# Second pass: transposing the next pair's coefficients through a whole PSUM bank shared with the second-axis product, with new waits and step order

A Trainium2 kernel in raw Bass, reviewed for correctness before it was run.

## The reference

~~~python
import numpy as np
import jax
import jax.numpy as jnp
def _softmax(x, axis=-1):
    return jax.nn.softmax(x, axis=axis)
def _gelu(x):
    return jax.nn.gelu(x, approximate=True)
def _silu(x):
    return jax.nn.silu(x)
def _sigmoid(x):
    return jax.nn.sigmoid(x)
def _layernorm(x, axis=-1, eps=1e-5):
    m = jnp.mean(x, axis=axis, keepdims=True)
    v = jnp.var(x, axis=axis, keepdims=True)
    return (x - m) / jnp.sqrt(v + eps)
def _scatter_add(tgt, idx, src, axis=0):
    return tgt.at[idx].add(src)
def _segment_sum(src, seg, n):
    return jax.ops.segment_sum(src, seg, n)
kernel_name = 'mk_conv_preact_d2_conv_nchw64_dcf710'
def setup_inputs(seed: int = 0):
    np.random.seed(seed)
    _w = jnp.asarray
    def _rec_inputs():
        import jax
        import jax.numpy as jnp
        _gk = jax.random.key(seed)
        x = -0.000125 + 0.9999 * jax.random.normal(jax.random.fold_in(_gk, 1), (32, 64, 128, 128), jnp.float32)
        return x
    x = _rec_inputs()
    def _L0_conv_setup():
        import jax, jax.numpy as jnp
        import numpy as np
        def dht_2d(x):
            axes = (2, 3)
            f = jnp.fft.fftn(x, axes=axes)
            ff = jnp.fft.fftn(x[..., ::-1, ::-1], axes=axes)
            result = f.real - ff.imag
            norm = jnp.sqrt(jnp.sum(result * result, axis=axes, keepdims=True))
            safe = jnp.where(norm != 0, norm, 1.0)
            return jnp.where(norm != 0, result / safe, 0.0)
        def idht_2d(X):
            n = X.shape[2] * X.shape[3]
            return dht_2d(X) / n
        def _neg_freq(a):
            return jnp.roll(jnp.flip(a, axis=(-1, -2)), shift=(1, 1), axis=(-1, -2))
        def compl_mul2d(x1, x2):
            x1n = _neg_freq(x1)
            x2n = _neg_freq(x2)
            t1 = jnp.einsum('bixy,ioxy->boxy', x1, x2 + x2n)
            t2 = jnp.einsum('bixy,ioxy->boxy', x1n, x2 - x2n)
            return 0.5 * (t1 + t2)
        key = jax.random.key(seed)
        k1, k2 = jax.random.split(key)
        B, Cin, Cout, H, W, M1, M2 = (32, 64, 64, 128, 128, 20, 20)
        scale = 1.0 / (Cin * Cout)
        x = jax.random.normal(k1, (B, Cin, H, W), dtype=jnp.float32)
        weights1 = scale * jax.random.uniform(k2, (Cin, Cout, M1, M2), dtype=jnp.float32)
        return {'x': x, 'weights1': weights1}
    _L0_conv_all = _L0_conv_setup()
    _L0_conv_in = {k: v for k, v in _L0_conv_all.items() if k in ('weights1', )}
    del _L0_conv_all
    def _L1_conv_setup():
        import jax, jax.numpy as jnp
        import numpy as np
        from jax import lax
        EPS = 1e-08
        def _depthwise_sobel(x):
            c = x.shape[1]
            kx = jnp.array([[-1.0, 0.0, 1.0], [-2.0, 0.0, 2.0], [-1.0, 0.0, 1.0]], dtype=x.dtype)
            ky = jnp.array([[1.0, 2.0, 1.0], [0.0, 0.0, 0.0], [-1.0, -2.0, -1.0]], dtype=x.dtype)
            wx = jnp.tile(kx[None, None], (c, 1, 1, 1))
            wy = jnp.tile(ky[None, None], (c, 1, 1, 1))
            dn = lax.conv_dimension_numbers(x.shape, wx.shape, ('NCHW', 'OIHW', 'NCHW'))
            gx = lax.conv_general_dilated(x, wx, window_strides=(1, 1), padding='SAME', dimension_numbers=dn, feature_group_count=c)
            gy = lax.conv_general_dilated(x, wy, window_strides=(1, 1), padding='SAME', dimension_numbers=dn, feature_group_count=c)
            return jnp.sqrt(gx * gx + gy * gy + EPS)
        key = jax.random.key(seed)
        x = jax.random.normal(key, (16, 64, 256, 256), dtype=jnp.float32)
        return {'x': x}
    _L1_conv_all = _L1_conv_setup()
    _L1_conv_in = {k: v for k, v in _L1_conv_all.items() if k in ()}
    del _L1_conv_all
    return {
        "x": x,
        "L0_conv_weights1": _L0_conv_in["weights1"],
    }
def reference(x, L0_conv_weights1):
    import jax
    import jax.numpy as jnp
    def _L0_conv_ref(x, weights1):
        import jax, jax.numpy as jnp
        import numpy as np
        def dht_2d(x):
            axes = (2, 3)
            f = jnp.fft.fftn(x, axes=axes)
            ff = jnp.fft.fftn(x[..., ::-1, ::-1], axes=axes)
            result = f.real - ff.imag
            norm = jnp.sqrt(jnp.sum(result * result, axis=axes, keepdims=True))
            safe = jnp.where(norm != 0, norm, 1.0)
            return jnp.where(norm != 0, result / safe, 0.0)
        def idht_2d(X):
            n = X.shape[2] * X.shape[3]
            return dht_2d(X) / n
        def _neg_freq(a):
            return jnp.roll(jnp.flip(a, axis=(-1, -2)), shift=(1, 1), axis=(-1, -2))
        def compl_mul2d(x1, x2):
            x1n = _neg_freq(x1)
            x2n = _neg_freq(x2)
            t1 = jnp.einsum('bixy,ioxy->boxy', x1, x2 + x2n)
            t2 = jnp.einsum('bixy,ioxy->boxy', x1n, x2 - x2n)
            return 0.5 * (t1 + t2)
        B, _, H, W = x.shape
        Cout = weights1.shape[1]
        M1, M2 = (weights1.shape[2], weights1.shape[3])
        x_ht = dht_2d(x)
        out_modes = compl_mul2d(x_ht[:, :, :M1, :M2], weights1)
        out_ht = jnp.zeros((B, Cout, H, W), dtype=x.dtype)
        out_ht = out_ht.at[:, :, :M1, :M2].set(out_modes)
        return idht_2d(out_ht)
    def _L1_conv_ref(x):
        import jax, jax.numpy as jnp
        import numpy as np
        from jax import lax
        EPS = 1e-08
        def _depthwise_sobel(x):
            c = x.shape[1]
            kx = jnp.array([[-1.0, 0.0, 1.0], [-2.0, 0.0, 2.0], [-1.0, 0.0, 1.0]], dtype=x.dtype)
            ky = jnp.array([[1.0, 2.0, 1.0], [0.0, 0.0, 0.0], [-1.0, -2.0, -1.0]], dtype=x.dtype)
            wx = jnp.tile(kx[None, None], (c, 1, 1, 1))
            wy = jnp.tile(ky[None, None], (c, 1, 1, 1))
            dn = lax.conv_dimension_numbers(x.shape, wx.shape, ('NCHW', 'OIHW', 'NCHW'))
            gx = lax.conv_general_dilated(x, wx, window_strides=(1, 1), padding='SAME', dimension_numbers=dn, feature_group_count=c)
            gy = lax.conv_general_dilated(x, wy, window_strides=(1, 1), padding='SAME', dimension_numbers=dn, feature_group_count=c)
            return jnp.sqrt(gx * gx + gy * gy + EPS)
        return _depthwise_sobel(x)
    def _gn(v, G=32, eps=1e-5):
        B_, C_, H_, W_ = v.shape
        g = v.reshape(B_, G, C_ // G, H_, W_)
        m = jnp.mean(g, axis=(2, 3, 4), keepdims=True)
        s = jnp.var(g, axis=(2, 3, 4), keepdims=True)
        return ((g - m) / jnp.sqrt(s + eps)).reshape(v.shape)
    def _ln_c(v, eps=1e-6):
        m = jnp.mean(v, axis=1, keepdims=True)
        s = jnp.var(v, axis=1, keepdims=True)
        return (v - m) / jnp.sqrt(s + eps)
    def _ln_t(v, eps=1e-5):
        m = jnp.mean(v, axis=-1, keepdims=True)
        s = jnp.var(v, axis=-1, keepdims=True)
        return (v - m) / jnp.sqrt(s + eps)
    def _to_tokens(v):
        B_, C_, H_, W_ = v.shape
        return v.reshape(B_, C_, H_ * W_).transpose(0, 2, 1)
    def _from_tokens(t, like):
        B_, C_, H_, W_ = like.shape
        return t.transpose(0, 2, 1).reshape(B_, C_, H_, W_)
    x = x + _L0_conv_ref(_gn(x), L0_conv_weights1)
    x = x + _L1_conv_ref(_gn(x))
    return x
_drawn_inputs = setup_inputs
def setup_inputs(seed=0):
    import zlib
    import numpy as np
    out = dict(_drawn_inputs(seed))
    spreads = {}
    factors = {}
    for name, (base, spread) in spreads.items():
        noise = np.random.default_rng([zlib.crc32(name.encode()), seed]).standard_normal(out[name].shape)
        drawn = base * np.exp(spread * noise) if base else spread * noise
        out[name] = jnp.asarray(drawn.astype(out[name].dtype))
    for name, factor in factors.items():
        out[name] = (out[name] * factor).astype(out[name].dtype)
    return out
~~~

## The kernel before

This version failed with a data race:

~~~text
PsumBankConflict: PSUM bank conflict (core 0): Activation READ(v_ps) and the earlier PE WRITE(v_ps) both use PSUM bank 0, partitions 0-31, and nothing orders them: the earlier instruction is PE instruction #4829 and engine Activation is only synchronized with PE instructions through #4825. Two engines may not access one 2048-byte PSUM bank within the same 32-partition quadrant at the same time, reads included and whether or not their bytes overlap (here partitions 0-127 on PE and 0-127 on Activation): the bank is one single-ported RAM per partition and the hardware does not arbitrate. On trn2 the NEFF runs to completion and NRT reports TRAINIUM_NC_ERROR_TYPE_PSUM_COLLISION (NRT_EXEC_COMPLETED_WITH_ERR, code 1004), a colliding read can return corrupted data and a colliding Activation or DVE write is mostly dropped; measured for every pairing of a PE write, an Activation read or write and a DVE read or write in one block, clean across quadrants and across banks. Order the two with a semaphore wait, or put them on different banks. (neuron-cc's scheduler fences such pairs, in a pass concourse does not run; Tile serializes the accesses to each PSUM bank.)
Prior Instruction I-6125 :  PE Matmult out=[dt.float32@v_ps_set+384:[[1024, 128], [1, 128]]] in=[dt.float32@mats_sb_set+896:[[1408, 128], [1, 128]], dt.float32@coef_set+128:[[5248, 128], [1, 128]]] start_tensor_calc=True stop_tensor_calc=True is_transpose=True tile_size=(128, 128) tile_position=(0, 0)  update:S[p2_pe_t]++1
[cut]
~~~

Parts that the change does not touch are left out, as marked.

~~~python
from contextlib import ExitStack
import concourse.bass as bass
import concourse.mybir as mybir
import numpy as np
FP32 = mybir.dt.float32
FP32R = mybir.dt.float32r
ALU = mybir.AluOpType
ACT = mybir.ActivationFunctionType
AX = mybir.AxisListType
B, C, H, W = 32, 64, 128, 128
MODES = 20
NPIX = H * W
PLANES = B * C
TILE = 128
TILES = PLANES // TILE
CHUNK = 16
CHUNKS = TILE // CHUNK
NCHUNK = PLANES // CHUNK
SLOTS = 4
HALF = 8
NB = 2 * MODES + 1
MM = MODES * MODES
SPLIT = 12
OHALF = C // 2
WCH = 8
MGRP = 16
NW = OHALF // WCH
GROUPS = MM // MGRP
BGRP = 4
BATCHES = -(-GROUPS // BGRP)
DVE_SCALED = 9
WIDE = 4
PITCH = 64
TGRP = (NB + 3) // 4
JGRP = 2
JGRPS = -(-NB // JGRP)
COEF_STEPS = 4
STEPS = TILE // HALF
HI_ACT = 7
RIGHT = 66
XSTEPS = SLOTS * CHUNK // HALF
EPS_NORM = 1e-5
EPS_SOBEL = 1e-8
SMALL = ["s1", "diffs", "s2", "mu", "tmp", "arg", "root", "scale", "new1", "new2", "isneg", "ms00", "m2",
         "xy", "var"]
MATS = ["flip", "flip2_neg", "flip_half", "flip2_neghalf", "smooth", "smooth_neg", "diff",
        "ident", "pair", "basis", "ones"]
def load_chunk(eng, buf, x_p, n, sem):
    for h in range(2):
        eng.dma_start(buf[:, HALF * h:HALF * (h + 1), :], x_p[:, bass.ds(n * CHUNK + HALF * h, HALF), :])\
            .then_inc(sem, 16)
def cos_index(j):
    return j
def sin_index(j):
    return MODES + j
def constants():
    n = np.arange(128)
# ... lines 58 to 68 left out
    m["smooth"], m["smooth_neg"], m["diff"] = smooth, -smooth, diff
    m["ident"], m["ones"] = np.eye(128), np.ones((128, 128))
    m["pair"] = np.kron(np.eye(64), np.ones((2, 2)))
    both = np.zeros((128, 128))
    both[0:NB] = basis
    both[64:64 + NB] = basis
    m["basis"] = both
    mats = np.stack([m[k] for k in MATS], 1)
    k2 = np.arange(MODES)
    w = n[:, None]
    second = np.zeros((128, NB, 3, MODES))
    for j in range(MODES + 1):
        late = th * (j + k2[None] * (w + 1))
        c, s = cos_index(j), sin_index(j)
        second[:, c, 0] = -np.sin(th * (k2[None] + 1) * w)
        second[:, c, 1] = np.cos(th * k2[None] * w) - np.sin(late)
        second[:, c, 2] = np.cos(th * k2[None] * w)
        if j:
            second[:, s, 0] = -np.cos(th * (k2[None] + 1) * w)
            second[:, s, 1] = -np.sin(th * k2[None] * w) - np.cos(late)
            second[:, s, 2] = -np.sin(th * k2[None] * w)
    return {"mats": mats.astype(np.float32), "first": np.pad(basis.T, ((0, 0), (0, PITCH - NB))).astype(np.float32),
            "second": second.reshape(128, NB, 3 * MODES).astype(np.float32)}
def build(nc, x, weights, mats_d, first_d, second_d, out):
    x_p = x.rearrange("b c h w -> h (b c) w")
# ... lines 94 to 96 left out
    with keep:
        def sb(ctx, name, shape, dt=FP32):
            return ctx.enter_context(nc.sbuf_tensor(name, shape, dt))
        def ps(ctx, name, shape):
            words = int(np.prod(shape[1:]))
            flat = ctx.enter_context(nc.psum_tensor(name, [128, -(-words // 512) * 512], FP32))
            letters = "abcd"[:len(shape) - 1]
            sizes = dict(zip(letters, shape[1:]))
            return flat[:, 0:words].rearrange(f"p ({' '.join(letters)}) -> p {' '.join(letters)}", **sizes)
        def sem(name):
            return keep.enter_context(nc.semaphore(name))
        mats = sb(keep, "mats_sb", [128, len(MATS), 128])
        first = sb(keep, "first_sb", [128, PITCH])
        xbuf = sb(keep, "xbuf", [128, SLOTS, CHUNK, W])
# ... lines 111 to 115 left out
        x_in = [sem(f"p2_x_in{s}") for s in range(XSTEPS)]
        def mat(name):
            return mats[:, MATS.index(name), :]
        mixing = ExitStack()
        with mixing:
            late = sb(mixing, "late", [128, TILES, MM])
            small = sb(mixing, "small", [128, 20, TILES])
            pass1(nc, sb, ps, sem, mat, x_p, mats, first, xbuf, modes, rows, late, small,
                  mats_d, first_d, second_d)
            mix(nc, sb, ps, sem, mat, w_i, x_p, xbuf, modes, rows, late, small, mean1, corner, mscale, x_in)
        pass2(nc, sb, ps, sem, mat, x_p, out_p, mats, xbuf, modes, rows, corner, mscale, x_in)
def x_of(xbuf, r):
    c, h = divmod(r, 2)
    return xbuf[:, c % SLOTS, HALF * h:HALF * (h + 1), :]
def planes_of(t, r, q):
    return bass.ds((2 * t + q) * TILE + 4 * r, 4)
def load_step(eng, xbuf, x_p, t, r, sem):
    for q in range(2):
        eng.dma_start(x_of(xbuf, r % XSTEPS)[:, 4 * q:4 * q + 4, :], x_p[:, planes_of(t, r, q), :]).then_inc(sem, 16)
def pass1(nc, sb, ps, sem, mat, x_p, mats, first, xbuf, modes, rows, late, small, mats_d, first_d, second_d):
    ctx = ExitStack()
    with ctx:
        second = sb(ctx, "second_sb", [128, NB, 3 * MODES])
        tmodes = sb(ctx, "tmodes", [128, 2, NB, TILE])
        x_hi = sb(ctx, "m_hi", [128, 2, HALF, RIGHT], FP32R)
        x_lo = sb(ctx, "m_lo", [128, 2, HALF, RIGHT], FP32R)
# ... lines 142 to 146 left out
        square = sb(ctx, "square", [128, 2, HALF, W])
        t_ps = [ps(ctx, f"t_ps{g}", [128, HALF, PITCH]) for g in range(2)]
        z_ps = [ps(ctx, f"z_ps{g}", [128, HALF, 64]) for g in range(2)]
        edge_ps = ps(ctx, "edge_ps", [128, 2, TILE, 2])
# ... lines 151 to 173 left out
        HALVES = 2 * CHUNKS
# ... lines 175 to 200 left out
        def _(pool):
            for part in (x_hi, x_lo):
                nc.gpsimd.memset(part[:, :, :, 0:RIGHT:RIGHT - 1].bitcast(FP32), 0.0).then_inc(padded, 1)
            def tile(i, par):
                for k in range(CHUNKS):
                    for g in range(2):
                        pool.wait_ge(hi_ready, i * HALVES + 2 * k + g + 1)
                        nc.gpsimd.tensor_tensor(x_lo[:, g, :, 1:65],
                                                xbuf[:, k % SLOTS, HALF * g:HALF * (g + 1), 64:],
                                                x_hi[:, g, :, 1:65].bitcast(FP32), ALU.subtract).then_inc(lo_ready, 1)
            over_tiles(pool, tile)
        @block.tensor
        def _(pe):
# ... lines 214 to 219 left out
            per_chunk = -(-NB // (CHUNKS - 1))
            def second_axis(i, par, k):
                if k == 0:
                    pe.wait_ge(first_out, (i + 1) * HALVES + 2)
# ... lines 224 to 236 left out
                if k == CHUNKS - 2:
                    mm.then_inc(pe_second, 1)
            def edges(i, par):
                pe.wait_ge(edge_in, (i + 1) * CHUNKS)
                pe.wait_ge(edge_muled, i + 2)
                for a, flip in enumerate(("flip_half", "flip2_neghalf")):
                    mm = nc.tensor.matmul(edge_ps[:, a], mat(flip), edge[:, par, :, :, a],
                                          start=a == 0, stop=True, skip_group_check=True)
                mm.then_inc(pe_edge, 1)
            def tile(i, par):
                for k in range(CHUNKS):
# ... lines 248 to 250 left out
                    for g in range(2):
                        pe.wait_ge(first_out, i * HALVES + 2 * k + g + 1)
                        for p in range(HALF):
                            mm = nc.tensor.matmul(t_ps[g][:, p, :], xs[:, HALF * g + p, :], first[:],
                                                  start=True, stop=True)
                        mm.then_inc(pe_first, 1)
                        if g and not is_first(i) and k < CHUNKS - 1:
                            second_axis(i - 1, 1 - par, k)
                        pe.wait_ge(mirrored, i * HALVES + 2 * k + g + 1)
                        pe.wait_ge(lo_ready, i * HALVES + 2 * k + g + 1)
                        for n, part in enumerate((x_hi, x_lo)):
                            nc.tensor.matmul(z_ps[g][:], flips[:, 0, :], part[:, g, :, 2:66],
                                             start=n == 0, stop=False)
                            mm = nc.tensor.matmul(z_ps[g][:], flips[:, 1, :], part[:, g, :, 0:64],
                                                  start=False, stop=n == 1)
                        mm.then_inc(pe_mirror, 1)
                    if k == 1 and not is_first(i):
                        edges(i - 1, 1 - par)
# ... lines 269 to 271 left out
            for t in range(TILES):
                if t == TILES - 1:
                    pe.wait_ge(tile_done, TILES)
                for a in range(2):
                    mm = nc.tensor.matmul(t_ps[0][:, a, t:t + 1], rows[:, a, t, :], mat("ones")[:, 0:1],
                                          start=True, stop=True, skip_group_check=True)
            mm.then_inc(stats_pe, 1)
            for k in range(CHUNKS - 1):
                second_axis(TILES - 1, 1, k)
        @block.scalar
        def _(act):
# ... lines 283 to 299 left out
            def tile(i, par):
# ... lines 301 to 304 left out
                for k in range(CHUNKS):
                    for g in range(2):
# ... lines 307 to 321 left out
                        nc.scalar.activation(tmodes[:, par, :, p0:p0 + HALF].rearrange("w t p -> w p t"),
                                             t_ps[g][:, :, 0:NB], ACT.Copy).then_inc(first_out, 1)
                if not is_first(i):
                    copy_modes(i - 1)
# ... lines 326 to 328 left out
        def _(dve):
# ... lines 330 to 332 left out
            dve.wait_ge(consts_in, 32)
            nc.vector.tensor_copy(flips[:, 0, :], mat("flip")).then_inc(flips_ready, 1)
            nc.vector.tensor_copy(flips[:, 1, :], mat("flip2_neg")).then_inc(flips_ready, 1)
            def edges(i, par):
                dve.wait_ge(pe_edge, i + 1)
# ... lines 338 to 342 left out
                nc.vector.tensor_reduce(edge_sum[:], edge_prod[:].rearrange("p n b a -> p n (b a)"),
                                        axis=AX.X, op=ALU.add).then_inc(edge_summed, 1)
                dve.wait_ge(edge_summed, i + 1)
                dve.wait_ge(chunk_done, (i + 1) * CHUNKS)
                row = rows[:, 0, bass.ds(i, 1), :]
                nc.vector.tensor_tensor(row, row, edge_sum[:].unsqueeze(1), ALU.add).then_inc(tile_done, 1)
            def tile(i, par):
                for k in range(CHUNKS):
                    slot = k % SLOTS
                    xs = xbuf[:, slot]
                    for g in range(2):
                        dve.wait_ge(squared, i * HALVES + 2 * k + g + 1)
                        p0 = CHUNK * k + HALF * g
                        nc.vector.tensor_reduce(rows[:, 1, bass.ds(i, 1), p0:p0 + HALF], square[:, g],
                                                axis=AX.X, op=ALU.add).then_inc(summed, 1)
                        dve.wait_ge(pe_mirror, i * HALVES + 2 * k + g + 3)
                        nc.vector.tensor_tensor(prod[:, k % 2, HALF * g:HALF * (g + 1), 0:64],
# ... lines 360 to 362 left out
                    nc.vector.tensor_reduce(rows[:, 0, bass.ds(i, 1), CHUNK * k:CHUNK * (k + 1)],
                                            prod[:, k % 2], axis=AX.X, op=ALU.add).then_inc(chunk_done, 1)
                    if k == 2 and not is_first(i):
                        edges(i - 1, 1 - par)
# ... lines 367 to 377 left out
def mix(nc, sb, ps, sem, mat, w_i, x_p, xbuf, modes, rows, late, small, mean1, corner, mscale, x_in):
    ctx = ExitStack()
    with ctx:
# ... lines 381 to 473 left out
        def _(pe):
# ... lines 475 to 479 left out
            for c in range(2):
                pe.wait_ge(w_low_in, (c + 1) * NW * 16)
                pe.wait_ge(w_flipped, (c + 1) * NW)
                for g in range(GROUPS):
                    n = c * GROUPS + g
                    if n >= 4:
                        pe.wait_ge(act_out if n % 2 == 0 else dve_out, n // 2 - 1)
                    for m in range(MGRP):
                        k = g * MGRP + m
                        mm = nc.tensor.matmul(mix_ps[n % 4][OHALF * c:OHALF * (c + 1), m, :],
                                              wmix[:, :, k], xmix[:].rearrange("p t q m -> p (t q) m")[:, :, k],
                                              start=True, stop=True)
                    mm.then_inc(mixed, 1)
            pe.wait_ge(sums_ready, 2)
            n1 = SMALL.index("new1")
# ... lines 495 to 550 left out
        def _(dve):
# ... lines 552 to 556 left out
            V = nc.vector
            s1, diffs, s2, mu, tmp, arg, root, scale, new1, new2, isneg, ms00, m2, xy, var = (
                small[:, n, :] for n in range(len(SMALL)))
            link(V.tensor_copy(s1, modes[:, :, 0]))
            dve.sem_inc(sums_ready, 1)
            dve.wait_ge(paired, 1)
            link(V.tensor_scalar(mu, pair_ps[:, 0, :], 1.0 / (2 * NPIX), None, ALU.mult))
            link(V.scalar_tensor_tensor(modes[:, :, 0], mu, -float(NPIX), s1, ALU.mult, ALU.add))
            link(V.tensor_tensor(arg, s1, modes[:, :, 0], ALU.add))
# ... lines 566 to 568 left out
            def inverse_root(n):
                link(V.tensor_scalar(isneg, arg, 0.0, None, ALU.is_le))
                V.tensor_tensor(arg, arg, isneg, ALU.max).then_inc(root_in, 1)
                dve.wait_ge(rooted, n)
                link(V.reciprocal(scale, root))
                link(V.tensor_scalar(isneg, isneg, -1.0, 1.0, ALU.mult, ALU.add))
                link(V.tensor_tensor(scale, scale, isneg, ALU.mult))
            inverse_root(1)
            dve.sem_inc(scale_ready, 1)
            m = modes[:, 0:DVE_SCALED]
            V.tensor_tensor(m, m, scale[:, 0:DVE_SCALED].unsqueeze(2).to_broadcast([128, DVE_SCALED, MM]), ALU.mult)\
# ... lines 580 to 587 left out
            def reduce_batch(b):
                dve.wait_ge(m_squared, b + 1)
                V.tensor_reduce(partial[:, 0, b, :], batch_view(0, b), axis=AX.X, op=ALU.add)
                dve.wait_ge(m_late, b + 1)
                V.tensor_reduce(partial[:, 1, b, :], batch_view(1, b), axis=AX.X, op=ALU.add)\
                    .then_inc(reduced, 1)
            todo = 0
            for n in range(1, 2 * GROUPS, 2):
                dve.wait_ge(mixed, n + 1)
                for dst, src in mixed_pieces(n):
                    cp = V.tensor_copy(dst, src)
                cp.then_inc(dve_out, 1)
                if todo < BATCHES and n >= batch(todo)[1] + 3:
                    reduce_batch(todo)
                    todo += 1
            for b in range(todo, BATCHES):
                reduce_batch(b)
            dve.wait_ge(reduced, BATCHES)
            link(V.tensor_tensor(tmp, modes[:, :, 0], modes[:, :, 0], ALU.mult))
            link(V.tensor_reduce(m2, partial[:, 0].rearrange("p b t -> p t b"), axis=AX.X, op=ALU.add))
            link(V.tensor_reduce(xy, partial[:, 1].rearrange("p b t -> p t b"), axis=AX.X, op=ALU.add))
            link(V.scalar_tensor_tensor(m2, tmp, 0.5, m2, ALU.mult, ALU.add))
            link(V.tensor_copy(arg, m2))
            inverse_root(2)
            V.tensor_copy(mscale[:, 0, :], scale)
            V.tensor_scalar(mscale[:, 1, :], scale, -1.0, None, ALU.mult)
            link(V.tensor_tensor(ms00, modes[:, :, 0], scale, ALU.mult))
            link(V.tensor_tensor(xy, xy, scale, ALU.mult))
# ... lines 616 to 619 left out
            link(V.scalar_tensor_tensor(new2, m2, float(NPIX), new2, ALU.mult, ALU.add))
            dve.sem_inc(sums_ready, 1)
            dve.wait_ge(paired, 2)
            link(V.tensor_scalar(mean1[:], pair_ps[:, 0, :], 1.0 / (2 * NPIX), None, ALU.mult))
            link(V.tensor_tensor(tmp, mean1[:], mean1[:], ALU.mult))
            link(V.scalar_tensor_tensor(var, pair_ps[:, 1, :], 1.0 / (2 * NPIX), tmp, ALU.mult, ALU.subtract))
            link(V.tensor_scalar(var, var, 0.0, EPS_NORM, ALU.max, ALU.add))
            link(V.reciprocal(var, var))
            link(V.tensor_tensor(corner[:], ms00, mean1[:], ALU.subtract))
            for n in range(2 * TILES // WIDE):
                t0 = n * WIDE % TILES
                value = (var if n * WIDE < TILES else mean1[:])[:, t0:t0 + WIDE]
                if n >= 2:
                    dve.wait_ge(widened, n - 1)
                V.tensor_tensor(diag[:, n % 2], mat("ident").unsqueeze(1).to_broadcast([128, WIDE, 128]),
                                value.unsqueeze(2).to_broadcast([128, WIDE, 128]), ALU.mult)\
                    .then_inc(diag_ready, 1)
def pass2(nc, sb, ps, sem, mat, x_p, out_p, mats, xbuf, modes, rows, corner, mscale, x_in):
    ctx = ExitStack()
    with ctx:
        coef = sb(ctx, "coef", [128, NB, 2, PITCH])
        coef_t = sb(ctx, "coef_t", [128, 2, TILE, PITCH])
        v_sb = sb(ctx, "v_sb", [128, 2, HALF // 2, W])
        u_hi = sb(ctx, "u_hi", [128, 2, HALF, W + 2], FP32R)
        u_lo = sb(ctx, "u_lo", [128, 2, HALF, W + 2], FP32R)
        stencil = sb(ctx, "stencil", [128, 4, 128], FP32R)
        grad = sb(ctx, "grad", [128, 2, 2, 512])
        eps = sb(ctx, "eps", [128, 1])
        v_ps = ps(ctx, "v_ps", [128, 2, 2 + JGRP, W])
        y_ps = ps(ctx, "y_ps", [128, 2, HALF // 2, W])
        g_ps = [ps(ctx, f"g_ps{h}", [128, 2, 4, W]) for h in range(2)]
        tile0_ps = [g_ps[0][:, 0], g_ps[0][:, 1], g_ps[1][:, 0], g_ps[1][:, 1], y_ps[:, 0], y_ps[:, 1]]
        stored = [sem(f"p2_stored{s}") for s in range(XSTEPS)]
        setup = sem("p2_setup")
        cleared = sem("p2_cleared")
        coef_zero = sem("p2_coef_zero")
        tile0_out = sem("p2_tile0_out")
        tile0_act = sem("p2_tile0_act")
        coef_main = sem("p2_coef_main")
        coef_ready = sem("p2_coef_ready")
        pe_t0 = sem("p2_pe_t0")
        pe_t = sem("p2_pe_t")
        coef_out = sem("p2_coef_out")
        pe_v = sem("p2_pe_v")
        v_out = sem("p2_v_out")
        pe_y = sem("p2_pe_y")
        centred = sem("p2_centred")
        hi_ready = sem("p2_hi_ready")
        lo_ready = sem("p2_lo_ready")
        pe_grad = sem("p2_pe_grad")
        squared = sem("p2_squared")
        added = sem("p2_added")
        rooted = sem("p2_rooted")
        finished = sem("p2_finished")
        PERIOD = 2 * STEPS
        PAIRS = TILES // 2
        ALL = TILES * STEPS
        block = ctx.enter_context(nc.Block())
        def over_steps(eng, step):
            step(0, 0)
            with eng.Fori(0, ALL // PERIOD - 1) as i:
                for r in range(1, PERIOD + 1):
                    step(i, r)
            for r in range(1, PERIOD):
                step(ALL // PERIOD - 1, r)
        def at(i, r):
            return i * PERIOD + r
        def before(i, r, n):
            return isinstance(i, int) and at(i, r) < n
        def beyond(i, r):
            return isinstance(i, int) and at(i, r) >= ALL
        def pair_of(i, r):
            return i + r // PERIOD
        def group_planes(i, r, q, k):
            return ((i + r // PERIOD) * 2 + q) * TILE + r % PERIOD * 4 + 2 * k
        @block.sync
        def _(sp):
            def store(t, r):
                done = sp.snap(t * PERIOD + r + 1)
                sp.wait_ge(finished, done)
                for q in range(2):
                    sp.dma_start(out_p[:, planes_of(t, r, q), :], x_of(xbuf, r % XSTEPS)[:, 4 * q:4 * q + 4, :])\
                        .then_inc(stored[r % XSTEPS], 16)
            def load_next(t, r):
                count = sp.snap((t * (PERIOD // XSTEPS) + r // XSTEPS + 1) * 32)
                sp.wait_ge(stored[r % XSTEPS], count)
                u = r + XSTEPS
                load_step(sp, xbuf, x_p, t + u // PERIOD, u % PERIOD, x_in[r % XSTEPS])
            with sp.Fori(0, PAIRS - 1) as t:
                for r in range(PERIOD):
                    store(t, r)
                    load_next(t, r)
            for r in range(PERIOD):
                store(PAIRS - 1, r)
                if r + XSTEPS < PERIOD:
                    load_next(PAIRS - 1, r)
            for slot in range(XSTEPS):
                sp.wait_ge(stored[slot], ALL // XSTEPS * 32)
        @block.gpsimd
        def _(pool):
            for par in range(2):
                nc.gpsimd.memset(coef_t[:, par, :, NB:PITCH], 0.0).then_inc(cleared, 1)
            for part in (u_hi, u_lo):
                nc.gpsimd.memset(part[:, :, :, 0:W + 2:W + 1].bitcast(FP32), 0.0).then_inc(cleared, 1)
            def low(i, r):
                pool.wait_ge(hi_ready, at(i, r) + 1)
                if not before(i, r, 2):
                    pool.wait_ge(pe_grad, at(i, r) * 2 - 2)
                nc.gpsimd.tensor_tensor(u_lo[:, r % 2, :, 1:W + 1], x_of(xbuf, r),
                                        u_hi[:, r % 2, :, 1:W + 1].bitcast(FP32), ALU.subtract)\
                    .then_inc(lo_ready, 1)
            def step(i, r):
                if not beyond(i, r + 1):
                    low(i, r + 1)
            low(0, 0)
            over_steps(pool, step)
        @block.tensor
        def _(pe):
            def transposes(i, r, g):
                t = pair_of(i, r) + 1
                if g == 0:
                    pe.wait_ge(coef_ready, t + 1)
                pe.wait_ge(coef_out, t * JGRPS + max(g - 1, 0))
                for j in range(JGRP * g, min(JGRP * (g + 1), NB)):
                    mm = nc.tensor.transpose(v_ps[:, g % 2, 2 + j - JGRP * g, :],
                                             coef[:, j].rearrange("p q k -> p (q k)"), mat("ident"))
                mm.then_inc(pe_t, 1)
            def second_axis(i, r):
                if r % PERIOD == 0:
                    pe.wait_ge(coef_out, (pair_of(i, r) + 1) * JGRPS)
                if not before(i, r, 1):
                    pe.wait_ge(v_out, at(i, r))
                for m in range(2):
                    p0 = r % PERIOD * 4 + 2 * m
                    for q in range(2):
                        k = slice(64 * q, 64 * q + NB)
                        mm = nc.tensor.matmul(
                            v_ps[:, q, m, :],
                            coef_t[k, r // PERIOD % 2, p0:p0 + 2, :].rearrange("k p j -> k (p j)"),
                            mat("basis")[k, :], start=True, stop=True)
                mm.then_inc(pe_v, 1)
            def first_axis(i, r):
                pe.wait_ge(v_out, at(i, r) + 1)
                if not before(i, r, 1):
                    pe.wait_ge(centred, at(i, r))
                for e in range(2):
                    k = slice(64 * e, 64 * e + NB)
                    mm = nc.tensor.matmul(y_ps[:, e], mat("basis")[k, :], v_sb[k, r % 2], start=True, stop=True)
                mm.then_inc(pe_y, 1)
            def sobel(i, r):
                pe.wait_ge(lo_ready, at(i, r) + 1)
                SMOOTH, SMOOTH_NEG, DIFF, DIFF_TWICE = range(4)
                taps = [[(SMOOTH_NEG, 0), (SMOOTH, 2)], [(DIFF, 0), (DIFF_TWICE, 1), (DIFF, 2)]]
                for h in range(2):
                    if not before(i, r, 1):
                        pe.wait_ge(added, at(i, r) * 2 + h - 1)
                    for axis in range(2):
                        todo = [(u, m, o) for m, o in taps[axis] for u in (u_hi, u_lo)]
                        for n, (u, m, o) in enumerate(todo):
                            mm = nc.tensor.matmul(g_ps[h][:, axis], stencil[:, m, :],
                                                  u[:, r % 2, 4 * h:4 * h + 4, o:o + W],
                                                  start=n == 0, stop=n == len(todo) - 1)
                    mm.then_inc(pe_grad, 1)
            pe.wait_ge(coef_ready, 1)
            for g in range(TGRP):
                if g >= len(tile0_ps):
                    pe.wait_ge((tile0_out, tile0_act)[g % 2], (g - len(tile0_ps)) // 2 + 1)
                for j in range(4 * g, min(4 * g + 4, NB)):
                    mm = nc.tensor.transpose(tile0_ps[g % len(tile0_ps)][:, j - 4 * g, :],
                                             coef[:, j].rearrange("p q k -> p (q k)"), mat("ident"))
                mm.then_inc(pe_t0, 1)
            second_axis(0, 0)
            second_axis(0, 1)
            pe.wait_ge(setup, 1)
            pe.wait_ge(cleared, 4)
            first_axis(0, 0)
            second_axis(0, 2)
            first_axis(0, 1)
            def step(i, r):
                s = r % PERIOD
                if not beyond(i, r + 3):
                    second_axis(i, r + 3)
                if not beyond(i, r + 2):
                    first_axis(i, r + 2)
                if 0 <= s - COEF_STEPS - 1 < JGRPS and not beyond(i, r - s + PERIOD):
                    transposes(i, r, s - COEF_STEPS - 1)
                sobel(i, r)
            over_steps(pe, step)
        @block.scalar
        def _(act):
            def high(i, r):
                act.wait_ge(centred, at(i, r) + 1)
                if not before(i, r, 2):
                    act.wait_ge(pe_grad, at(i, r) * 2 - 2)
                nc.scalar.activation(u_hi[:, r % 2, :, 1:W + 1], x_of(xbuf, r), ACT.Copy).then_inc(hi_ready, 1)
            def copy_v(i, r):
                act.wait_ge(pe_v, at(i, r) + 1)
                if not before(i, r, 2):
                    act.wait_ge(pe_y, at(i, r) - 1)
                nc.scalar.activation(v_sb[:, r % 2].rearrange("p (q m) w -> p q m w", q=2), v_ps[:, :, 0:2],
                                     ACT.Copy).then_inc(v_out, 1)
            def squares(i, r, h):
                act.wait_ge(pe_grad, at(i, r) * 2 + h + 1)
                if not before(i, r, 2):
                    act.wait_ge(finished, at(i, r) - 1)
                nc.scalar.activation(grad[:, r % 2, h], g_ps[h][:, 0].rearrange("p n w -> p (n w)"), ACT.Square)
                across = g_ps[h][:, 1].rearrange("p n w -> p (n w)")
                nc.scalar.activation(across, across, ACT.Square).then_inc(squared, 1)
            def roots(i, r, h):
                act.wait_ge(added, at(i, r) * 2 + h + 1)
                inv_var = rows[:, 0].rearrange("p t n -> p (t n)")
                for k in range(2):
# ... lines 832 to 834 left out
                a.then_inc(rooted, 1)
            for g in range(1, TGRP, 2):
                act.wait_ge(pe_t0, g + 1)
                n = min(4, NB - 4 * g)
                nc.scalar.activation(coef_t[:, 0, :, 4 * g:4 * g + n].rearrange("k p j -> k j p"),
                                     tile0_ps[g % len(tile0_ps)][:, 0:n, :], ACT.Copy).then_inc(tile0_act, 1)
            act.wait_ge(setup, 1)
            for u in range(3):
                copy_v(0, u)
            high(0, 0)
            def step(i, r):
                if not beyond(i, r + 1):
                    high(i, r + 1)
                if not beyond(i, r + 3):
                    copy_v(i, r + 3)
                if not before(i, r, 1):
                    roots(i, r - 1, 0)
                    roots(i, r - 1, 1)
                squares(i, r, 0)
                squares(i, r, 1)
            over_steps(act, step)
            roots(ALL // PERIOD - 1, PERIOD - 1, 0)
            roots(ALL // PERIOD - 1, PERIOD - 1, 1)
        @block.vector
        def _(dve):
            V = nc.vector
            def copy_coef(i, r, g):
                t = pair_of(i, r) + 1
                n = min(JGRP, NB - JGRP * g)
                dve.wait_ge(pe_t, (t - 1) * JGRPS + g + 1)
                V.tensor_copy(coef_t[:, (r // PERIOD + 1) % 2, :, JGRP * g:JGRP * g + n].rearrange("k p j -> k j p"),
                              v_ps[:, g % 2, 2:2 + n, :]).then_inc(coef_out, 1)
            def centre(i, r):
                dve.wait_ge(pe_y, at(i, r) + 1)
                dve.wait_ge(x_in[r % XSTEPS], (i * (PERIOD // XSTEPS) + r // XSTEPS + 1) * 32)
                xs = x_of(xbuf, r).rearrange("p (k q) w -> p q k w", q=2)
                V.tensor_tensor(xs, xs, y_ps[:], ALU.add).then_inc(centred, 1)
            def add(i, r, h):
                dve.wait_ge(squared, at(i, r) * 2 + h + 1)
                f = grad[:, r % 2, h]
                V.tensor_tensor(f, f, g_ps[h][:, 1].rearrange("p n w -> p (n w)"), ALU.add).then_inc(added, 1)
            def coefficients(t, part, q):
                n = MODES
                m = modes[:, bass.ds(2 * t + q, 1), :].rearrange("p t (a b) -> p (t a) b", b=n)
                c0, c1, s1 = slice(0, n), slice(1, n + 1), slice(n + 1, 2 * n + 1)
                plus, minus = (mscale[:, a, bass.ds(2 * t + q, 1)] for a in range(2))
                if part == 0:
                    V.tensor_scalar(coef[:, c0, q, c0], m, plus, None, ALU.mult).then_inc(coef_main, 1)
                elif part == 1:
                    V.tensor_scalar(coef[:, n + 1:2 * n, q, n + 1:2 * n], m[:, 1:, 1:], minus, None, ALU.mult)
                elif part == 2:
                    V.tensor_scalar(coef[:, s1, q, c1], m, minus, None, ALU.mult)
                else:
                    V.tensor_scalar(coef[:, c1, q, s1], m, minus, None, ALU.mult)
                    if q == 1:
                        dve.wait_ge(coef_main, t * 2 + 2)
                        V.tensor_copy(coef[:, 0, :, 0], corner[:, bass.ds(2 * t, 2)]).then_inc(coef_ready, 1)
            def finish(i, r, h):
                mean = rows[:, 1].rearrange("p t n -> p (t n)")
                dve.wait_ge(rooted, at(i, r) * 2 + h + 1)
                for k in range(2):
                    xs = x_of(xbuf, r)[:, 4 * h + 2 * k:4 * h + 2 * k + 2, :].rearrange("p n w -> p (n w)")
                    v = V.scalar_tensor_tensor(
                        xs, xs, mean[:, bass.ds(group_planes(i, r, h, k), 1)],
                        grad[:, r % 2, h, 256 * k:256 * (k + 1)], ALU.add, ALU.add)
                if h == 1:
                    v.then_inc(finished, 1)
            V.memset(coef[:], 0.0).then_inc(coef_zero, 1)
            dve.wait_ge(coef_zero, 1)
            for part in range(4):
                for q in range(2):
                    coefficients(0, part, q)
            for n, m in enumerate(("smooth", "smooth_neg", "diff")):
                V.tensor_copy(stencil[:, n, :], mat(m))
            V.tensor_scalar(stencil[:, 3, :], mat("diff"), 2.0, None, ALU.mult)
            V.memset(eps[:], EPS_SOBEL).then_inc(setup, 1)
            for g in range(0, TGRP, 2):
                dve.wait_ge(pe_t0, g + 1)
                n = min(4, NB - 4 * g)
                V.tensor_copy(coef_t[:, 0, :, 4 * g:4 * g + n].rearrange("k p j -> k j p"),
                              tile0_ps[g % len(tile0_ps)][:, 0:n, :]).then_inc(tile0_out, 1)
            dve.wait_ge(cleared, 4)
            dve.wait_ge(tile0_act, TGRP // 2)
            dve.wait_ge(tile0_out, TGRP - TGRP // 2)
            dve.sem_inc(coef_out, JGRPS)
            centre(0, 0)
            centre(0, 1)
            def step(i, r):
                s = r % PERIOD
                if not before(i, r, 1):
                    add(i, r - 1, 1)
                if not beyond(i, r + 2):
                    centre(i, r + 2)
                if 1 <= s <= COEF_STEPS and not beyond(i, r - s + PERIOD):
                    for part in range(4 // COEF_STEPS * (s - 1), 4 // COEF_STEPS * s):
                        for q in range(2):
                            coefficients(pair_of(i, r) + 1, part, q)
                if 0 <= s - COEF_STEPS - 1 < JGRPS and not beyond(i, r - s + PERIOD):
                    copy_coef(i, r, s - COEF_STEPS - 1)
                if not before(i, r, 1):
                    finish(i, r - 1, 0)
                add(i, r, 0)
                if not before(i, r, 1):
                    finish(i, r - 1, 1)
            over_steps(dve, step)
            add(ALL // PERIOD - 1, PERIOD - 1, 1)
            finish(ALL // PERIOD - 1, PERIOD - 1, 0)
            finish(ALL // PERIOD - 1, PERIOD - 1, 1)
def kernel(x, L0_conv_weights1):
    import concourse.bacc as bacc
    from concourse.bass_utils import run_bass_kernel_spmd
    nc = bacc.Bacc("TRN2", target_bir_lowering=False, num_devices=1)
    arrays = {"x": np.ascontiguousarray(x), "weights": np.ascontiguousarray(L0_conv_weights1), **constants()}
    aps = {k: nc.dram_tensor(k, v.shape, mybir.dt.from_np(v.dtype), kind="ExternalInput").ap()
           for k, v in arrays.items()}
    out = nc.dram_tensor("out", (B, C, H, W), FP32, kind="ExternalOutput").ap()
    build(nc, aps["x"], aps["weights"], aps["mats"], aps["first"], aps["second"], out)
    r = run_bass_kernel_spmd(nc, [arrays], core_ids=[0])
    return r.results[0]["out"]
~~~

## The change

The second pass must transpose the next pair's 41 coefficient planes while the current pair is processed, although all eight PSUM banks are taken. This version borrows all of `v_ps` bank 0 as `t_ps` between the copy-out of one second-axis product and the start of the next, and moves four planes per group in 11 groups. PE waits on `v_out` before it transposes into the bank, and on `coef_out` before the next second-axis product writes there. `sobel` is split by half, so that the transposes run between the halves and the Vector copy follows `add(i, r, 0)`.

~~~diff
--- before.py
+++ after.py
@@ -31,10 +31,8 @@
 DVE_SCALED = 9
 WIDE = 4
 PITCH = 64
 TGRP = (NB + 3) // 4
-JGRP = 2
-JGRPS = -(-NB // JGRP)
 COEF_STEPS = 4
 STEPS = TILE // HALF
 HI_ACT = 7
 RIGHT = 66
@@ -644,9 +642,10 @@
         u_lo = sb(ctx, "u_lo", [128, 2, HALF, W + 2], FP32R)
         stencil = sb(ctx, "stencil", [128, 4, 128], FP32R)
         grad = sb(ctx, "grad", [128, 2, 2, 512])
         eps = sb(ctx, "eps", [128, 1])
-        v_ps = ps(ctx, "v_ps", [128, 2, 2 + JGRP, W])
+        v_ps = ps(ctx, "v_ps", [128, 2, 4, W])
+        t_ps = v_ps[:, 0]
         y_ps = ps(ctx, "y_ps", [128, 2, HALF // 2, W])
         g_ps = [ps(ctx, f"g_ps{h}", [128, 2, 4, W]) for h in range(2)]
         tile0_ps = [g_ps[0][:, 0], g_ps[0][:, 1], g_ps[1][:, 0], g_ps[1][:, 1], y_ps[:, 0], y_ps[:, 1]]
         stored = [sem(f"p2_stored{s}") for s in range(XSTEPS)]
@@ -689,8 +688,11 @@
         def beyond(i, r):
             return isinstance(i, int) and at(i, r) >= ALL
         def pair_of(i, r):
             return i + r // PERIOD
+        def group(i, r):
+            g = r % PERIOD - 1 - COEF_STEPS
+            return g if 0 <= g < TGRP and not beyond(i, r - r % PERIOD + PERIOD) else None
         def group_planes(i, r, q, k):
             return ((i + r // PERIOD) * 2 + q) * TILE + r % PERIOD * 4 + 2 * k
         @block.sync
         def _(sp):
@@ -738,16 +740,15 @@
             def transposes(i, r, g):
                 t = pair_of(i, r) + 1
                 if g == 0:
                     pe.wait_ge(coef_ready, t + 1)
-                pe.wait_ge(coef_out, t * JGRPS + max(g - 1, 0))
-                for j in range(JGRP * g, min(JGRP * (g + 1), NB)):
-                    mm = nc.tensor.transpose(v_ps[:, g % 2, 2 + j - JGRP * g, :],
-                                             coef[:, j].rearrange("p q k -> p (q k)"), mat("ident"))
+                pe.wait_ge(v_out, at(i, r) + 4)
+                for j in range(4 * g, min(4 * g + 4, NB)):
+                    mm = nc.tensor.transpose(t_ps[:, j - 4 * g, :], coef[:, j].rearrange("p q k -> p (q k)"), mat("ident"))
                 mm.then_inc(pe_t, 1)
-            def second_axis(i, r):
-                if r % PERIOD == 0:
-                    pe.wait_ge(coef_out, (pair_of(i, r) + 1) * JGRPS)
+            def second_axis(i, r, after_group=None):
+                if after_group is not None:
+                    pe.wait_ge(coef_out, (pair_of(i, r) + 1) * TGRP + after_group + 1)
                 if not before(i, r, 1):
                     pe.wait_ge(v_out, at(i, r))
                 for m in range(2):
                     p0 = r % PERIOD * 4 + 2 * m
@@ -765,22 +766,22 @@
                 for e in range(2):
                     k = slice(64 * e, 64 * e + NB)
                     mm = nc.tensor.matmul(y_ps[:, e], mat("basis")[k, :], v_sb[k, r % 2], start=True, stop=True)
                 mm.then_inc(pe_y, 1)
-            def sobel(i, r):
-                pe.wait_ge(lo_ready, at(i, r) + 1)
+            def sobel(i, r, h):
+                if h == 0:
+                    pe.wait_ge(lo_ready, at(i, r) + 1)
+                if not before(i, r, 1):
+                    pe.wait_ge(added, at(i, r) * 2 + h - 1)
                 SMOOTH, SMOOTH_NEG, DIFF, DIFF_TWICE = range(4)
                 taps = [[(SMOOTH_NEG, 0), (SMOOTH, 2)], [(DIFF, 0), (DIFF_TWICE, 1), (DIFF, 2)]]
-                for h in range(2):
-                    if not before(i, r, 1):
-                        pe.wait_ge(added, at(i, r) * 2 + h - 1)
-                    for axis in range(2):
-                        todo = [(u, m, o) for m, o in taps[axis] for u in (u_hi, u_lo)]
-                        for n, (u, m, o) in enumerate(todo):
-                            mm = nc.tensor.matmul(g_ps[h][:, axis], stencil[:, m, :],
-                                                  u[:, r % 2, 4 * h:4 * h + 4, o:o + W],
-                                                  start=n == 0, stop=n == len(todo) - 1)
-                    mm.then_inc(pe_grad, 1)
+                for axis in range(2):
+                    todo = [(u, m, o) for m, o in taps[axis] for u in (u_hi, u_lo)]
+                    for n, (u, m, o) in enumerate(todo):
+                        mm = nc.tensor.matmul(g_ps[h][:, axis], stencil[:, m, :],
+                                              u[:, r % 2, 4 * h:4 * h + 4, o:o + W],
+                                              start=n == 0, stop=n == len(todo) - 1)
+                mm.then_inc(pe_grad, 1)
             pe.wait_ge(coef_ready, 1)
             for g in range(TGRP):
                 if g >= len(tile0_ps):
                     pe.wait_ge((tile0_out, tile0_act)[g % 2], (g - len(tile0_ps)) // 2 + 1)
@@ -797,14 +798,15 @@
             first_axis(0, 1)
             def step(i, r):
                 s = r % PERIOD
                 if not beyond(i, r + 3):
-                    second_axis(i, r + 3)
+                    second_axis(i, r + 3, group(i, r - 1) if r else None)
                 if not beyond(i, r + 2):
                     first_axis(i, r + 2)
-                if 0 <= s - COEF_STEPS - 1 < JGRPS and not beyond(i, r - s + PERIOD):
-                    transposes(i, r, s - COEF_STEPS - 1)
-                sobel(i, r)
+                sobel(i, r, 0)
+                if group(i, r) is not None:
+                    transposes(i, r, group(i, r))
+                sobel(i, r, 1)
             over_steps(pe, step)
         @block.scalar
         def _(act):
             def high(i, r):
@@ -859,12 +861,12 @@
         def _(dve):
             V = nc.vector
             def copy_coef(i, r, g):
                 t = pair_of(i, r) + 1
-                n = min(JGRP, NB - JGRP * g)
-                dve.wait_ge(pe_t, (t - 1) * JGRPS + g + 1)
-                V.tensor_copy(coef_t[:, (r // PERIOD + 1) % 2, :, JGRP * g:JGRP * g + n].rearrange("k p j -> k j p"),
-                              v_ps[:, g % 2, 2:2 + n, :]).then_inc(coef_out, 1)
+                n = min(4, NB - 4 * g)
+                dve.wait_ge(pe_t, (t - 1) * TGRP + g + 1)
+                V.tensor_copy(coef_t[:, (r // PERIOD + 1) % 2, :, 4 * g:4 * g + n].rearrange("k p j -> k j p"),
+                              t_ps[:, 0:n, :]).then_inc(coef_out, 1)
             def centre(i, r):
                 dve.wait_ge(pe_y, at(i, r) + 1)
                 dve.wait_ge(x_in[r % XSTEPS], (i * (PERIOD // XSTEPS) + r // XSTEPS + 1) * 32)
                 xs = x_of(xbuf, r).rearrange("p (k q) w -> p q k w", q=2)
@@ -915,9 +917,9 @@
                               tile0_ps[g % len(tile0_ps)][:, 0:n, :]).then_inc(tile0_out, 1)
             dve.wait_ge(cleared, 4)
             dve.wait_ge(tile0_act, TGRP // 2)
             dve.wait_ge(tile0_out, TGRP - TGRP // 2)
-            dve.sem_inc(coef_out, JGRPS)
+            dve.sem_inc(coef_out, TGRP)
             centre(0, 0)
             centre(0, 1)
             def step(i, r):
                 s = r % PERIOD
@@ -928,13 +930,13 @@
                 if 1 <= s <= COEF_STEPS and not beyond(i, r - s + PERIOD):
                     for part in range(4 // COEF_STEPS * (s - 1), 4 // COEF_STEPS * s):
                         for q in range(2):
                             coefficients(pair_of(i, r) + 1, part, q)
-                if 0 <= s - COEF_STEPS - 1 < JGRPS and not beyond(i, r - s + PERIOD):
-                    copy_coef(i, r, s - COEF_STEPS - 1)
                 if not before(i, r, 1):
                     finish(i, r - 1, 0)
                 add(i, r, 0)
+                if group(i, r) is not None:
+                    copy_coef(i, r, group(i, r))
                 if not before(i, r, 1):
                     finish(i, r - 1, 1)
             over_steps(dve, step)
             add(ALL // PERIOD - 1, PERIOD - 1, 1)
~~~

## The check

The check is the build for the chip, then a run in the instruction-level simulator with its race detector on. The run must end, and the outputs must be finite and agree with the reference within bounds. The ways it can end:

A. it passes
B. a data race: two accesses to the same memory (SBUF, PSUM or DRAM) that nothing orders, a PSUM bank conflict among them
C. a semaphore race: a wait that different increments can meet, or an increment or clear that is not ordered with a wait and can change what the wait sees
D. deadlock or hang: instructions wait on each other for ever, whether the build finds the cycle, the simulator stops, or the run times out
E. NaN or inf turns up in an output or on the way
F. wrong values: finite, but they differ from the reference by more than the check allows
G. a read of memory that was never written or still holds another tile's data, or an access out of bounds
H. the build refuses the kernel: no space, an operand or instruction that the hardware rules do not allow, or a check of the builder such as low-precision accumulation
I. the chip stops the program with an error

## The review, before the run

**Constants.** `TGRP` = 11, `PERIOD` = 32, `ALL` = 256. `v_ps`, `y_ps` and the two `g_ps` fill all 8 banks. `t_ps` is bank 0.

**Bank 0 inside the loop.**
- PE step r runs `second_axis(r+3)`, then transposes, then at step r+1 `second_axis(r+4)`.
- The transposes wait for `v_out >= at(i, r) + 4`, which is the completion of `copy_v(r+3)`. This orders the ACT read, which raced in the old version.
- The next `second_axis` waits for `coef_out >= (i+1)*11 + g + 1`. The seed is 11, each period adds 11, and group g adds one more, so this is exactly `copy_coef` of group g.
- ACT's next read follows `pe_v`, so ACT and DVE are apart too.
- Bank 1 belongs to PE and ACT only, ordered by `v_out` and `pe_v`.

**Counts.**
- `pe_t` waits for `(t-1)*11 + g + 1`, which is right.
- `group` is active for s = 5..15 and is None in the last pair on both engines.
- Group 10 is awaited at r = 16, well before the next pair's `second_axis` at r = 29.

**Deadlock.** At step r, `copy_v(r+3)` needs only `second_axis(r+3)` and earlier steps. `copy_coef` needs the transposes, which precede `sobel(r, 1)`. No cycle found.

**Reuse of `coef`.** DVE rewrites it only after it has waited for the last transpose. Safe.

**Startup, the least trusted place.**
- The old `second_axis` held `if r % PERIOD == 0: pe.wait_ge(coef_out, ...)`. At `second_axis(0, 0)` this was PE's only wait for tile 0's coefficients.
- DVE raises `coef_out` by `dve.sem_inc(coef_out, TGRP)` only after `cleared`, `tile0_act` and `tile0_out` are complete. That one wait therefore covered Pool, ACT and DVE.
- The new wait exists only when `after_group is not None`. The prologue still calls `second_axis(0, 0)` and `second_axis(0, 1)` without it, and the `v_out` wait is skipped for step 0.
- Before that call PE has waited for `coef_ready >= 1`, `tile0_out >= 3` (groups 0, 2, 4) and `tile0_act >= 2` (groups 1, 3).
- DVE's copies of groups 6, 8, 10 and ACT's of 5, 7, 9 are unordered with PE. Group 10 cannot start before PE's final transpose raises `pe_t0` to 11, and PE goes straight on to the matmul.
- `second_axis(0, 0)` reads `coef_t[k, 0, 0:4, :]` over all 64 columns. The copies write columns 4g..4g+3 of every plane, so the bytes overlap.
- Pool's memset of columns 41..63 is also unordered, because `pe.wait_ge(cleared, 4)` stands after these calls.
- A second hole follows. Group 10 sits in `tile0_ps[4]`, which is `y_ps[:, 0]`. `first_axis(0, 0)` writes that bank after waiting only for `setup`, `cleared` and `v_out`, and DVE raises `setup` before its tile-0 copies. That is a DVE read and a PE write in one bank with no order, which the Trainium skill's PSUM page calls a collision.
- The stale bytes probably hold earlier finite data from the first pass or the mixing, so a race report should precede any NaN report.

**Values, older doubt.** The `coef_t` parity uses `r // PERIOD`. Inside the loop `copy_coef` always writes half 1, while `second_axis` reads half 0 for r < 32 and half 1 only for 32..35. Pairs 1 to 7 would reuse pair 0's coefficients for steps 4..31. The spectral term is tiny, but `corner` also carries the group mean, so this could matter once the races are gone. The change does not touch it.

**Shapes.** Group 10 has n = 1 and slices agree on both sides. The fp32 transposes into a whole bank are legal.

Chances: A 3%, B 89%, C 1%, D 1%, E 1%, F 2%, G 2%, H 1%, I 0%.

Forecast: B.

## The result

The version failed with a data race.

~~~text
RaceCondition: Single-core race (core 0)
READ(coef_t) without proper synchronization with prior op WRITE(coef_t) which is Pool instruction #275, but this READ is only synchronized with Pool instructions through #274.
Prior Instruction I-5440 :  PL Memset out=[dt.float32@coef_t_set+41:[[16384, 128], [64, 128], [1, 23]]] mode=Const constant=0  update:S[p2_cleared]++1
Current Instruction I-5886 :  PE Matmult out=[dt.float32@v_ps_set:[[1024, 128], [1, 128]]] in=[dt.float32@mats_sb_set+1152:[[1408, 41], [1, 128]], dt.float32@coef_t_set:[[16384, 41], [1, 128]]] start_tensor_calc=True stop_tensor_calc=True tile_size=(64, 128) tile_position=(0, 0) 
~~~

## The repair

A later version passed the same check. Against the failing version:

~~~diff
--- before.py
+++ after.py
@@ -783,18 +783,19 @@
                 mm.then_inc(pe_grad, 1)
             pe.wait_ge(coef_ready, 1)
             for g in range(TGRP):
                 if g >= len(tile0_ps):
                     pe.wait_ge((tile0_out, tile0_act)[g % 2], (g - len(tile0_ps)) // 2 + 1)
                 for j in range(4 * g, min(4 * g + 4, NB)):
                     mm = nc.tensor.transpose(tile0_ps[g % len(tile0_ps)][:, j - 4 * g, :],
                                              coef[:, j].rearrange("p q k -> p (q k)"), mat("ident"))
                 mm.then_inc(pe_t0, 1)
+            pe.wait_ge(coef_out, TGRP)
             second_axis(0, 0)
             second_axis(0, 1)
             pe.wait_ge(setup, 1)
             pe.wait_ge(cleared, 4)
             first_axis(0, 0)
             second_axis(0, 2)
             first_axis(0, 1)
             def step(i, r):
                 s = r % PERIOD
~~~

## Why

**Where the message points.** The write is `Memset out=[dt.float32@coef_t_set+41:[[16384, 128], [64, 128], [1, 23]]]`. A partition of `coef_t` holds 2 × 128 × 64 = 16384 words, and the second half would start at 8192. Offset 41 with 23 columns is therefore the `par = 0` trip of `nc.gpsimd.memset(coef_t[:, par, :, NB:PITCH], 0.0)`.

The read is a matmul with moving operand `mats_sb_set+1152`. That is 9 × 128, the matrix `basis`. Its other operand starts at `coef_t` word 0 and takes 128 words on 41 partitions: `q = 0`, `m = 0`, `p0 = 0`, half 0. Only `second_axis(0, 0)` in the prologue reads there. The same step of the next pair has `r = 32` and reads the other half. The 128 words are planes 0 and 1 with all 64 columns, so they include columns 41 to 63.

**What lost the order.** The old `second_axis` held `if r % PERIOD == 0:` with a wait on `coef_out`. At `second_axis(0, 0)` it waited for the seed that DVE adds after `dve.wait_ge(cleared, 4)`, `dve.wait_ge(tile0_act, TGRP // 2)` and `dve.wait_ge(tile0_out, TGRP - TGRP // 2)`. The change put the wait under `if after_group is not None:` instead, and the prologue calls pass nothing. The `v_out` wait is skipped for step 0.

What PE has waited for by then is `coef_ready >= 1`, `tile0_out >= 3` and `tile0_act >= 2`. None of these depends on Pool's clears. `pe.wait_ge(cleared, 4)` stands after `second_axis(0, 1)`, which is too late.

**What the message does not list.** By the same reading, the tile-0 copies of groups 5 to 10 were unordered with this matmul. Group 10 passes through `tile0_ps[4]`, which is `y_ps[:, 0]`, and `first_axis(0, 0)` writes that bank with no wait on DVE's copy of it. The run stopped at the first hit, so no message shows these.

**The repair.** One line is added before `second_axis(0, 0)`: `pe.wait_ge(coef_out, TGRP)`. `copy_coef` raises `coef_out` only inside the steps, and DVE reaches those after `dve.sem_inc(coef_out, TGRP)`. The value 11 therefore comes from that seed alone, after all four Pool clears, ACT's five copies and DVE's six. This is a cure and does not merely quiet the checker: it orders every writer of tile 0 before the first read, and it covers the `y_ps` bank because `first_axis(0, 0)` comes later on PE.

It closes no cycle. The seed needs `pe_t0` at 11 from PE, which the transposes above the new line give. The diff shown has no other line, and the version passed.

Raising only `pe.wait_ge(cleared, 4)` above `second_axis(0, 0)` would answer the printed message but leave the copies unordered (not run).

**The earlier race.** The former conflict, ACT reading `v_ps` while PE transposed into its bank, is answered by `pe.wait_ge(v_out, at(i, r) + 4)`. The `coef_out` wait of the next `second_axis` keeps DVE's read of that bank ahead of PE's next write. The passing run bears both out.

**Not settled.** The half of `coef_t` is chosen by `r // PERIOD`, which does not change with the loop variable. Read literally, later pairs use pair 0's half for steps 4 to 31. The repaired version passed with this code, so any effect stays within the bounds, but no run measures it.

## On a chip

Yes, harm is likely, though less through the reported write than through the copies beside it: columns 41 to 63 only reach rows 41 to 63 of each half of `v_sb`, which `first_axis` does not read, while a late copy of group 10 leaves column 40 stale in the first step's product. The `y_ps[:, 0]` overlap could also raise a bank collision. This rests on the code and on the Trainium skill's PSUM page, which says the hardware does not arbitrate such accesses; no chip run is shown.

## The review in hindsight

The review chose the right letter and the right place. The deciding step was "The new wait exists only when `after_group is not None`", followed by a list of what PE had really waited for before `second_axis(0, 0)`. It named the Pool memset that the checker reported, and also the DVE and ACT copies that the repair orders as well.

One wording is wrong and one point is missing. It called the old wait "PE's only wait for tile 0's coefficients", although `coef_ready` and the partial `tile0_out` and `tile0_act` waits also concern tile 0, as its own next lines show. It rightly listed the memset as unordered, but did not say which of the unordered writes could harm the result: the slice `k = slice(64 * e, 64 * e + NB)` in `first_axis` shows that columns 41 to 63 never reach the output, so the copies are the harmful part.

The parity doubt was rightly kept low, since the repaired version passed with that code unchanged.

## What to carry to other kernels

When a wait is replaced because its purpose inside a loop has changed, list everything the old wait covered, the prologue calls included. A wait on a semaphore seeded after other waits stands in for all of those waits, here three engines' setup work. Check each call site that leaves the new optional argument at its default, and write down which semaphore values that engine has really seen by then. A race report names one unordered pair, so look for the others on the same buffer before choosing the repair.
